# A change to a kernel

A Trainium2 kernel in Tile. Each change is traced through the code before it is run; then its result is given, and at the end why.

## The inputs

From the reference program:

~~~python
kernel_name = 'mk_xattn_ffn_d4_seqx_r8_c1eb67'
~~~

The reference program's inputs, by name, type and shape:

~~~text
x: float32 [4, 256, 256]
ctx_2048: float32 [4, 1601, 256]
pos_BxS2: int32 [4, 1601]
itok_BxS_4096_4607: int32 [4, 256]
L0_xattn_W_qkv: float32 [768, 256]
L0_xattn_W_o: float32 [256, 256]
L0_xattn_beta_q: float32 []
L0_xattn_beta_k: float32 []
L0_xattn_gate: float32 []
L0_xattn_log_tau: float32 []
L0_ffn_W1: float32 [8, 256, 512]
L0_ffn_b1: float32 [8, 512]
L0_ffn_W2: float32 [8, 512, 512]
L0_ffn_b2: float32 [8, 512]
L0_ffn_W3: float32 [8, 512, 256]
L0_ffn_b3: float32 [8, 256]
L0_ffn_Wg: float32 [256, 8]
L0_ffn_bg: float32 [8]
L1_xattn_Wq: float32 [2048, 256]
L1_xattn_Wk: float32 [512, 256]
L1_xattn_Wv: float32 [512, 256]
L1_xattn_Wo: float32 [256, 2048]
L1_xattn_q_norm_w: float32 [128]
L1_xattn_k_norm_w: float32 [128]
L1_ffn_weight: float32 [256, 256]
L1_ffn_scale_weight: float32 [256]
L1_ffn_bias: float32 [256]
L2_xattn_q_w: float32 [256, 256]
L2_xattn_q_b: float32 [256]
L2_xattn_k_w: float32 [256, 256]
L2_xattn_k_b: float32 [256]
L2_xattn_v_w: float32 [256, 256]
L2_xattn_v_b: float32 [256]
L2_xattn_k_img_w: float32 [256, 256]
L2_xattn_k_img_b: float32 [256]
L2_xattn_v_img_w: float32 [256, 256]
L2_xattn_v_img_b: float32 [256]
L2_xattn_o_w: float32 [256, 256]
L2_xattn_o_b: float32 [256]
L2_xattn_norm_q_w: float32 [256]
L2_xattn_norm_k_w: float32 [256]
L2_xattn_norm_k_img_w: float32 [256]
L2_ffn_Wg: float32 [256, 8]
L2_ffn_W1: float32 [8, 256, 352]
L2_ffn_W3: float32 [8, 256, 352]
L2_ffn_W2: float32 [8, 352, 256]
L2_ffn_sw1: float32 [256, 352]
L2_ffn_sw3: float32 [256, 352]
L2_ffn_sw2: float32 [352, 256]
L3_xattn_Wq: float32 [256, 2048]
L3_xattn_Wk: float32 [256, 512]
L3_xattn_Wv: float32 [256, 512]
L3_xattn_Wo: float32 [2048, 256]
L3_xattn_q_norm_w: float32 [128]
L3_xattn_k_norm_w: float32 [128]
L3_ffn_w_gate: float32 [256, 8]
L3_ffn_w_gate_up: float32 [8, 256, 256]
L3_ffn_w_down: float32 [8, 128, 256]
L3_ffn_w_sh_gate_up: float32 [256, 1024]
L3_ffn_w_sh_down: float32 [512, 256]
~~~

## The kernel

This version passes the check below. Parts that the changes do not touch are left out, as marked.

~~~python
import math
from contextlib import ExitStack, contextmanager
import concourse.bass as bass
import concourse.tile as tile
from concourse import mybir
from concourse._compat import with_exitstack
from concourse.masks import make_identity, make_upper_triangular
F32 = mybir.dt.float32
I32 = mybir.dt.int32
AF = mybir.ActivationFunctionType
ALU = mybir.AluOpType
AX = mybir.AxisListType
P = 128
B = 4
S = 256
D = 256
NC_ = 2
NJ = B * S // P
NCTX = 1601
IMG = 257
TXT = NCTX - IMG
E = 8
TOPK0 = 54
KVH, GRP, HD = 4, 4, 128
NH2, HD2 = 16, 16
# ... lines 26 to 29 left out
CAP = B * S // E
# ... lines 31 to 42 left out
def kernel_body(ctx: ExitStack, tc: tile.TileContext, A, out: bass.AP):
    nc = tc.nc
    pp = ctx.enter_context(tc.tile_pool(name="persist", bufs=1))
    sm = ctx.enter_context(tc.tile_pool(name="small", bufs=4))
    pools = {}
    def ps_tile(shape, tag):
        return pools["ps"].tile(shape, F32, tag=tag, name=tag, bufs=pools[tag])
    def ps_sc():
        return ps_tile([P, 2, 512], "sc")
    def ps_tr():
        return ps_tile([P, 512], "tr")
    def ps_acc():
        return ps_tile([P, 512], "acc")
    def small(shape, tag, bufs=4):
        return sm.tile(shape, F32, tag=tag, name=tag, bufs=bufs)
    @contextmanager
    def rings(n, **banks):
        pools.update(banks or dict(sc=2, tr=2, acc=2))
        with ExitStack() as st:
            for k, bufs, space in (("w", n, "SB"), ("c", 1, "SB"), ("ps", 2, bass.MemoryType.PSUM)):
                if bufs:
                    pools[k] = st.enter_context(
                        tc.tile_pool(name=k + "pool", bufs=bufs, space=getattr(bass.MemoryType, space))
                    )
            yield
    def wslot():
        return pools["w"].tile([P, 4096], F32, tag="w", name="w")
    turn = [0]
    def evac(o, i, engines="av"):
        e = engines[turn[0] % len(engines)]
        turn[0] += 1
        if e == "v":
            nc.vector.tensor_copy(o, i)
        else:
            nc.scalar.copy(o, i)
    X = []
    for j in range(NJ):
        xj = pp.tile([P, D], F32, tag=f"x{j}", name=f"x{j}")
        nc.sync.dma_start(xj, A["x"][j * P : (j + 1) * P, :])
        X.append(xj)
    ident = pp.tile([P, P], F32, tag="ident", name="ident")
    make_identity(nc, ident)
    mhalf = pp.tile([P, E], F32, tag="mhalf", name="mhalf")
    nc.gpsimd.memset(mhalf, -0.5)
    revi = pp.tile([P, E], F32, tag="revi", name="revi")
    nc.gpsimd.iota(revi, [[-1, E]], base=E, channel_multiplier=0, allow_small_or_imprecise_dtypes=True)
    cst = pp.tile([P, 72], F32, tag="cst", name="cst")
    nc.sync.dma_start(cst, A["consts"])
    hmask, invf = cst[:, 0:8], cst[:, 8:72]
    def rsqrt(dst, src, mul, eps, n, k):
        t = small([P, E], "rsq_t")
        nc.vector.tensor_scalar(t[:n, :k], src, mul, eps, ALU.mult, ALU.add)
        nc.gpsimd.tensor_tensor(dst, t[:n, :k], mhalf[:n, :k], ALU.pow)
# ... lines 96 to 102 stand in the diff
                for tt in range(2):
                    j = hf * 4 + pr * 2 + tt
                    st = small([P, 6], "bnst")
                    nc.vector.bn_stats(st, X[j])
                    mv = small([P, 2], "bnmv")
                    nc.vector.bn_aggr(mv, st)
                    rstd = small([P, 1], "rstd")
                    rsqrt(rstd, mv[:, 1:2], 1.0, 1e-5, P, 1)
                    xl = nat[j] if nat is not None else small([P, D], "xl", 2)
                    nc.vector.tensor_scalar(xl, X[j], mv[:, 0:1], rstd, ALU.subtract, ALU.mult)
                    for c in range(NC_):
                        nc.tensor.transpose(pv[:, c, tt * P : (tt + 1) * P], xl[:, c * P : (c + 1) * P], ident)
                evac(xt[:, :, pr * S : (pr + 1) * S], pv)
            halves.append(xt)
        return halves
    def xtok(xT, j, c):
        return xT[j // 4][:, c, (j % 4) * P : (j % 4 + 1) * P]
    def load_ctxT(b):
        t = pools["c"].tile([P, NC_, NCTX], F32, tag="ctxT", name="ctxT")
        nc.sync.dma_start(t, A["ctxT"][b])
        return t
    def residual(j, ps):
        nc.vector.tensor_tensor(X[j], ps, X[j], ALU.add)
    def bc(ap, n):
        return ap.unsqueeze(2).to_broadcast([P, NJ, n])
    def router(pool, xT, wg, bias=None):
        ps = ps_acc()
        pv = ps[:, 0 : NJ * E].rearrange("p (j e) -> p j e", e=E)
        for j in range(NJ):
            for c in range(NC_):
                nc.tensor.matmul(pv[:, j, :], xtok(xT, j, c), wg[:, c, :], start=(c == 0), stop=(c == NC_ - 1))
        lg = pool.tile([P, NJ, E], F32, tag="lg", name="lg")
        if bias is None:
            nc.vector.tensor_copy(lg, pv)
        else:
            nc.vector.tensor_tensor(lg, pv, bias.unsqueeze(1).to_broadcast([P, NJ, E]), ALU.add)
        mx = small([P, NJ], "rt_mx")
        nc.vector.tensor_reduce(mx, lg, AX.X, ALU.max)
        nc.vector.tensor_tensor(lg, lg, bc(mx, E), ALU.subtract)
        nc.scalar.activation(lg, lg, AF.Exp)
        s = small([P, NJ], "rt_s")
        nc.vector.tensor_reduce(s, lg, AX.X, ALU.add)
        nc.vector.reciprocal(s, s)
        pr = pool.tile([P, NJ, E], F32, tag="probs", name="probs")
        nc.vector.tensor_tensor(pr, lg, bc(s, E), ALU.mult)
        return pr
    def first_max(pool, p, tag):
        mx = small([P, NJ], tag + "_m")
        nc.vector.tensor_reduce(mx, p, AX.X, ALU.max)
        oh = pool.tile([P, NJ, E], F32, tag=tag, name=tag)
        nc.vector.tensor_tensor(oh, p, bc(mx, E), ALU.is_equal)
        nc.vector.tensor_tensor(oh, oh, revi.unsqueeze(1).to_broadcast([P, NJ, E]), ALU.mult)
        w = small([P, NJ], tag + "_w")
        nc.vector.tensor_reduce(w, oh, AX.X, ALU.max)
        nc.vector.tensor_tensor(oh, oh, bc(w, E), ALU.is_equal)
        return mx, oh
    def top2(pool, p):
        m1, o1 = first_max(pool, p, "oh1")
        rest = pool.tile([P, NJ, E], F32, tag="rest", name="rest")
# ... lines 162 to 169 left out
    def topk_attention(xT):
        with (
            tc.tile_pool(name="l0a", bufs=2) as pool,
            tc.tile_pool(name="l0a1", bufs=1) as one,
        ):
            w = wslot()
            nc.sync.dma_start(w[:, 0:1024], A["l0a_w"])
            wq = w[:, 0:512].rearrange("p (c o) -> p c o", c=NC_)
            wo = w[:, 512:1024].rearrange("p (c o) -> p c o", c=NC_)
# ... lines 179 to 192 left out
            ch = chunks(NCTX)
            for b in range(B):
                ctxT = load_ctxT(b)
# ... lines 196 to 201 left out
                QT = pool.tile([P, NC_, S], F32, tag="QT", name="QT")
# ... lines 203 to 212 left out
                PT = pool.tile([P, len(ch), S], F32, tag="PT", name="PT")
                rs = []
                for tt in range(2):
                    sc = pool.tile([P, NCTX], F32, tag="sc", name="sc")
                    for o in range(0, NCTX, 1024):
                        wd = min(1024, NCTX - o)
                        st = ps_sc()
# ... lines 220 to 229 left out
                    work = pool.tile([P, NCTX], F32, tag="work", name="work")
                    src = sc
                    for r in range(rounds):
                        nc.vector.max(m8[:, r, :], src)
                        if r < rounds - 1:
                            nc.vector.match_replace(work, m8[:, r, :], src, LOWEST)
                            src = work
# ... lines 237 to 247 left out
                OT = pool.tile([P, NC_, S], F32, tag="OT", name="OT")
# ... lines 249 to 279 left out
    def dense_moe(xT, tabs):
        with (
            tc.tile_pool(name="l0f", bufs=2) as pool,
            tc.tile_pool(name="l0f1", bufs=1) as one,
        ):
# ... lines 285 to 293 left out
            _, _, comb = top2(one, probs)
# ... lines 295 to 325 left out
    def rope_tables(pool, tabs):
        nch = tabs[0].shape[1] - S // P
# ... lines 328 to 368 left out
    def gqa(xT, key, tabs=None):
        rope = tabs is not None
        ch = chunks(NCTX + (S if rope else 0))
        nch = len(ch)
        lead = S // P if rope else 0
        W = nch * 32
        lens = [sum(max(0, min(32, n - 32 * r)) for _, n in ch) for r in range(4)]
        pairs = [ch[i : i + 2] for i in range(0, nch, 2)]
        units = B * KVH
        steps = [(u, tt, pr) for u in range(units) for tt in range(2) for pr in range(2)]
        ET = mybir.EngineType
        with (
            tc.tile_pool(name=key, bufs=2) as pool,
            tc.tile_pool(name=key + "1", bufs=1) as one,
            tc.manual_schedule(engines={ET.PE, ET.Activation, ET.DVE, ET.Pool}),
        ):
# ... lines 385 to 398 left out
            def at(slot, phase, *fs):
                todo.setdefault((slot, phase), []).extend(fs)
            def weights(u):
                kv = u % KVH
                w = pool.tile([P, 1536], F32, tag="w", name="w")
                wo = pool.tile([P, GRP, D], F32, tag="wo", name="wo", bufs=3)
                wq = w[:, 0:1024].rearrange("p (c o) -> p c o", c=NC_)
                wkv = w[:, 1024:1536].rearrange("p (c o) -> p c o", c=NC_)
                for t, n in ((wkv, "_wkv"), (wq, "_wq")):
                    nc.sync.dma_start(t, A[key + n].rearrange("p (c h o) -> p c h o", c=NC_, h=KVH)[:, :, kv, :])
                nc.sync.dma_start(wo, A[key + "_wo"].rearrange("p (k h o) -> p k h o", k=KVH, h=GRP)[:, kv])
                state[u] = dict(wq=wq, wkv=wkv, wo=wo)
            def produce_keys(u, g, t):
                b = u // KVH
                pair = pairs[g]
# ... lines 414 to 418 left out
                def fetch():
                    if c0 >= lead:
                        v["x"] = pool.tile([P, NC_, 2 * P], F32, tag="cx", name="cx", bufs=4)
                        nc.sync.dma_start(v["x"][:, :, 0 : m * n], A["ctxT"][b, :, :, o : o + m * n])
                    if rope:
                        v["tab"] = pool.tile([P, 2, 2, HD], F32, tag="tab", name="tab", bufs=4)
                        nc.sync.dma_start(v["tab"][:, 0:m], tabs[b][:, c0 : c0 + m])
                def project():
                    st = state[u]
                    if g == 0:
                        st["KT"] = pool.tile([P, 4, W], F32, tag="KT", name="KT")
                        st["V"] = pool.tile([P, nch, HD], F32, tag="V", name="V", bufs=3)
# ... lines 431 to 437 left out
                def norm():
                    sq = pool.tile([P, HD], F32, tag="sq", name="sq", bufs=1)
                    ss = small([P, 2], "ss")
                    for i in range(m):
                        nc.scalar.activation(sq[:n], v["ps"][:n, i, 0:HD], AF.Square, accum_out=ss[:n, i : i + 1])
                    v["rs"] = small([P, 2], "rs")
                    rsqrt(v["rs"][:n, :m], ss[:n, :m], 1.0 / HD, 1e-6, n, m)
                    evac(state[u]["V"][:n, c0 : c0 + m, :], v["ps"][:n, :m, HD:])
                def scale():
                    v["k"] = pool.tile([P, 2, HD], F32, tag="nk", name="nk", bufs=4)
                    for i in range(m):
                        nc.scalar.activation(
                            v["k"][:n, i, :], v["ps"][:n, i, 0:HD], AF.Copy, scale=v["rs"][:n, i : i + 1]
                        )
                def rotate():
                    turn_heads(v["k"][:n, :m], v["tab"][:n, 0:m, 0], v["tab"][:n, 0:m, 1], n, m)
                def transpose():
                    v["tr"] = ps_tr()
                    for i in range(m):
                        nc.tensor.transpose(v["tr"][:, i * P : i * P + n], v["k"][:n, i, :], ident[:n, :n])
                def out():
                    KT, tr = state[u]["KT"], v["tr"]
                    if n == P:
                        evac(
                            KT[:, :, c0 * 32 : (c0 + m) * 32].rearrange("p r (k i) -> p k r i", k=m),
                            tr[:, 0 : m * P].rearrange("p (k r i) -> p k r i", k=m, r=4),
                        )
                    else:
                        for r in range(-(-n // 32)):
                            k = min(32, n - 32 * r)
                            evac(KT[:, r, c0 * 32 : c0 * 32 + k], tr[:, r * 32 : r * 32 + k])
# ... lines 469 to 477 left out
            def begin(t, project, norm, scale, rotate, transpose, out):
                at(t, "pe", project)
                at(t + 1, "early", norm)
                at(t + 1, "late", scale)
                if rope:
                    at(t + 2, "early", rotate)
                at(t + 2 + rope, "pe", transpose)
                at(t + 3 + rope, "early", out)
            def produce_queries(u, tt, t):
                b = u // KVH
                v = {}
                def fetch():
                    if rope:
                        v["tab"] = pool.tile([P, 2, HD], F32, tag="tabq", name="tabq")
                        nc.sync.dma_start(v["tab"], tabs[b][:, nch + tt])
                def project():
                    if tt == 0:
                        state[u]["QT"] = pool.tile([P, 2, GRP * P], F32, tag="QT", name="QT")
                    v["ps"] = ps_tr()
                    for c in range(NC_):
                        nc.tensor.matmul(
                            v["ps"], xtok(xT, b * 2 + tt, c), state[u]["wq"][:, c, :], start=(c == 0), stop=(c == NC_ - 1)
                        )
                    v["ps"] = v["ps"].rearrange("p (g o) -> p g o", g=GRP)
                def norm():
                    sq = pool.tile([P, GRP, HD], F32, tag="sqq", name="sqq", bufs=1)
                    nc.scalar.activation(sq, v["ps"], AF.Square)
                    ss = small([P, 4], "ssq", 2)
                    nc.vector.tensor_reduce(ss, sq, AX.X, ALU.add)
                    v["rs"] = small([P, 4], "rsq", 2)
                    rsqrt(v["rs"], ss, 1.0 / HD, 1e-6, P, GRP)
                def scale():
# ... lines 510 to 522 left out
                def transpose():
                    v["tr"] = ps_tr()
                    for g in range(GRP):
                        nc.tensor.transpose(v["tr"][:, g * P : (g + 1) * P], v["q"][:, g, :], ident)
                def out():
                    evac(state[u]["QT"][:, tt, :], v["tr"])
                at(t - 3, "early", fetch)
                begin(t, project, norm, scale, rotate, transpose, out)
            def scores(i, q):
                u, tt, pr = steps[i]
                st = state[u]
# ... lines 534 to 536 left out
                if q % 2 == 0:
                    pes.append(pool.tile([P, 4, W], F32, tag="pe", name="pe", bufs=4))
# ... lines 539 to 551 left out
                def rest():
                    for sc, w, top, s in made:
                        nc.vector.tensor_reduce(top, sc, AX.X, ALU.max, negate=True)
                        nc.scalar.activation(w, sc, AF.Exp, bias=top, accum_out=s)
                return rest
            def combine(i):
# ... lines 558 to 560 left out
                def turn():
                    tr = ps_tr()
                    for k in range(2):
                        nc.tensor.transpose(tr[0:8, k * P : (k + 1) * P], ms[:, k, :], ident)
                    v["m"], v["s"] = (tr[0:8, k * P : (k + 1) * P].rearrange("p (r t) -> p r t", r=4) for k in range(2))
# ... lines 566 to 571 left out
                def total():
                    fs = small([P, 4, 32], "fs", 2)[0:8]
# ... lines 574 to 578 left out
                    nc.tensor.transpose(v["tr"][:, 0:8], v["f"].rearrange("p r t -> p (r t)"), ident[0:8, 0:8])
                def scale(g):
                    if g == 0:
                        v["fac"] = small([P, 8], "fac", 2)
                        nc.vector.tensor_copy(v["fac"], v["tr"][:, 0:8])
                    for a in range(4):
                        w = pes[g][:, a, :]
                        nc.gpsimd.tensor_scalar(w, w, v["fac"][:, g * 4 + a : g * 4 + a + 1], 1.0, ALU.mult, ALU.mult)
                def blocks(g):
                    if g == 0:
                        state[steps[i]] = pool.tile([P, nch, 2 * P], F32, tag="PT", name="PT")
# ... lines 590 to 600 left out
            def values(i):
                u, tt, pr = steps[i]
# ... lines 603 to 605 left out
                def part(q):
                    if q == 0:
                        v["ps"] = ps_acc()
                    V, PT = state[u]["V"], state[steps[i]]
# ... lines 610 to 614 left out
                def out():
                    if pr == 0:
                        state["OT"] = pool.tile([P, GRP * P], F32, tag="OT", name="OT")
                    evac(state["OT"][:, pr * 2 * P : (pr + 1) * 2 * P], v["ps"][:, 0 : 2 * P])
                    del state[steps[i]]
                def project():
                    v["ps"] = ps_tr()
                    for g in range(GRP):
                        nc.tensor.matmul(
                            v["ps"][:, :D], state["OT"][:, g * P : (g + 1) * P], state[u]["wo"][:, g, :],
                            start=(g == 0), stop=(g == GRP - 1),
                        )
                for q in range(4):
                    at(t + q, "pe", lambda q=q: part(q))
                at(t + 4, "early", out)
                if pr:
                    at(t + 4, "pe", project)
                    at(t + 5, "early", lambda: residual(j, v["ps"][:, :D]))
            weights(0)
            weights(1)
            for u in range(units):
                t0 = 16 * (u - 1) - 4 if u else -13
                n = len(pairs) + 2
                if u > 1:
                    at(t0 - 3, "early", lambda u=u: weights(u))
                for g in range(n):
                    t = t0 + (g // 2 if u == 0 else g * 12 // n)
                    if g < 2:
                        produce_queries(u, g, t)
                    else:
                        produce_keys(u, g - 2, t)
            end = 4 * len(steps) + 7
            for t in range(-16, end):
                i, q = divmod(t + 4, 4)
                rest = scores(i, q) if 0 <= i < len(steps) else None
                if q == 0 and 1 <= i <= len(steps):
                    combine(i - 1)
                    values(i - 1)
                for phase in ("early", "mid", "late", "last", "pe"):
                    if phase == "mid" and rest:
                        rest()
                    for f in todo.pop((t, phase), ()):
                        f()
            if todo:
                raise ValueError("work left over")
    def linear(xT):
        with tc.tile_pool(name="l1f", bufs=1) as one:
            w = wslot()
            nc.sync.dma_start(w[:, 0:512], A["l1f_w"])
            wt = w[:, 0:512].rearrange("p (c o) -> p c o", c=NC_)
            sb = one.tile([P, 2, D], F32, tag="sb", name="sb")
            nc.sync.dma_start(sb, A["l1f_sb"].partition_broadcast(P))
            ws = one.tile([P, NC_, D], F32, tag="ws", name="ws")
            nc.vector.tensor_tensor(ws, wt, sb[:, 0, :].unsqueeze(1).to_broadcast([P, NC_, D]), ALU.mult)
            for j in range(NJ):
                ps = ps_acc()
                for c in range(NC_):
                    nc.tensor.matmul(ps[:, :D], xtok(xT, j, c), ws[:, c, :], start=(c == 0), stop=(c == NC_ - 1))
                nc.gpsimd.tensor_tensor(X[j], X[j], sb[:, 1, :], ALU.add)
                residual(j, ps[:, :D])
# ... lines 675 to 689 stand in the diff
            wtx = w[:, 0:1024].rearrange("p (c o) -> p c o", c=NC_)
# ... lines 691 to 729 stand in the diff
                nc.scalar.activation(sq[:n], src, AF.Square, accum_out=ss[:n])
# ... lines 731 to 913 stand in the diff
        gv = g[:n, :wd]
        if len(dst.shape) == 3:
            gv = gv.rearrange("p (c t) -> p c t", c=dst.shape[1])
        nc.scalar.activation(gv, psg, AF.Silu)
        nc.vector.tensor_tensor(dst, psu, gv, ALU.mult)
    def capacity_moe(xT, nat):
        with (
            tc.tile_pool(name="l2f", bufs=2) as pool,
            tc.tile_pool(name="l2f1", bufs=1) as one,
        ):
            wg = one.tile([P, NC_, E], F32, tag="wg", name="wg")
            nc.sync.dma_start(wg, A["l2f_wg"])
            shw = wslot()
            nc.sync.dma_start(shw[:, 0:2176], A["l2f_sw"])
            def views(w):
                return (
                    w[:, 0 : 2 * H2].rearrange("p (c h) -> p c h", c=2),
                    w[:, 2 * H2 : 4 * H2].rearrange("p (c h) -> p c h", c=2),
                    w[:, 4 * H2 : 4 * H2 + 3 * D].rearrange("p (c h) -> p c h", c=3),
                )
            tri = one.tile([P, P], F32, tag="tri", name="tri")
            make_upper_triangular(nc, tri, val=1.0, diag=True)
            ones = one.tile([P, P], F32, tag="ones", name="ones")
            nc.gpsimd.memset(ones, 1.0)
            slot = one.tile([P, CAP], F32, tag="slot", name="slot")
            nc.gpsimd.iota(slot, [[1, CAP]], base=0, channel_multiplier=0, allow_small_or_imprecise_dtypes=True)
            probs = router(one, xT, wg)
            gate, oh = first_max(one, probs, "oh1")
            ps = ps_acc()
# ... lines 943 to 946 left out
            place = one.tile([P, NJ, E], F32, tag="place", name="place")
            nc.vector.tensor_tensor(place, pv, oh, ALU.mult)
            nc.vector.tensor_scalar_add(place, place, -1.0)
            seat = one.tile([P, NJ, E, CAP], F32, tag="seat", name="seat")
            for j in range(NJ):
                nc.vector.tensor_tensor(
                    seat[:, j], slot.unsqueeze(1).to_broadcast([P, E, CAP]),
                    place[:, j, :].unsqueeze(2).to_broadcast([P, E, CAP]), ALU.is_equal,
                )
            xd = one.tile([P, NC_, E * CAP], F32, tag="xd", name="xd")
            for c in range(NC_):
                for k in range(2):
                    ps = ps_acc()
# ... lines 960 to 965 left out
                    evac(xd[:, c, k * 512 : (k + 1) * 512], ps)
# ... lines 967 to 1006 left out
            for j in range(NJ):
                sT = pool.tile([P, E, P], F32, tag="sT", name="sT")
                for k in range(2):
                    tr = ps_tr()
# ... lines 1011 to 1017 left out
    def shared_moe(xT):
        with (
            tc.tile_pool(name="l3f", bufs=2) as pool,
            tc.tile_pool(name="l3f1", bufs=1) as one,
# ... lines 1022 to 1081 left out
    with rings(3):
        with tc.tile_pool(name="nat", bufs=1) as natp:
# ... lines 1084 to 1095 left out
def _layout(np, a):
# ... lines 1097 to 1120 left out
    for key, name in (("l1a", "L1_xattn_"), ("l3a", "L3_xattn_")):
        g = lambda k: a[name + k]
        wq, wk, wv, wo = (g(k).T if key == "l1a" else g(k) for k in ("Wq", "Wk", "Wv", "Wo"))
        r[key + "_wq"] = _fold(np, wq)
        kv = np.stack([wk.reshape(D, KVH, HD), wv.reshape(D, KVH, HD)], 2)
# ... lines 1126 to 1164 left out
~~~

## The check

Each version is built for the chip and then run in the instruction-level simulator with its race detector on. The run must end, and the outputs must be finite and agree with the reference within bounds. A version can fail by a data race, a semaphore race, a deadlock, NaN or inf, wrong values, a read of memory that it has not written, or a refusal by the build. The simulator fills memory that was never written with NaN and refuses most reads of bytes that still belong to an earlier tile. Tile gives a tile its slot at its first write; tiles of one tag take their slots in the order in which the code first writes them, while other ready work may be reordered; a deadlock over slots is found when the kernel is built.

## Change 1, to the kernel above

~~~diff
--- before.py
+++ after.py
@@ -96,7 +96,7 @@
     def layernorm(nat=None):
         halves = []
         for hf in range(2):
-            xt = pp.tile([P, NC_, 512], F32, tag="xlnT", name="xlnT", bufs=3)
+            xt = pp.tile([P, NC_, 512], F32, tag="xlnT", name="xlnT", bufs=2)
             for pr in range(2):
                 ps = ps_tr()
                 pv = ps.rearrange("p (c t) -> p c t", c=NC_)
@@ -675,15 +675,19 @@
     def image_text(xT):
         ch = chunks(NCTX)
         nch = len(ch)
+        pairs = [ch[i : i + 2] for i in range(0, nch, 2)]
         mixed = TXT // P
         half = TXT - mixed * P
         G4 = NH2 // 4
         VW = HD2 + 1
         SEGS = [(0, 512), (512, 512), (1024, TXT - 1024), (TXT, IMG)]
-        quads = [ch[i : i + 4] for i in range(0, nch, 4)]
+        LEN = 16
+        groups = [(b, g) for b in range(B) for g in range(G4)]
+        ET = mybir.EngineType
         with (
             tc.tile_pool(name="l2a", bufs=2) as pool,
             tc.tile_pool(name="l2a1", bufs=1) as one,
+            tc.manual_schedule(engines={ET.PE, ET.Activation, ET.DVE, ET.Pool}),
         ):
             w = one.tile([P, 3072], F32, tag="w", name="w")
             nc.sync.dma_start(w, A["l2a_w"])
@@ -691,39 +695,39 @@
             wim = w[:, 1024:2048].rearrange("p (c o) -> p c o", c=NC_)
             wq = w[:, 2048:2560].rearrange("p (c o) -> p c o", c=NC_)
             wo = w[:, 2560:3072].rearrange("p (c o) -> p c o", c=NC_)
-            nwk = one.tile([P, 3, D], F32, tag="nwk", name="nwk")
+            kvp = one.tile([P, 3, 3 * D], F32, tag="kvp", name="kvp")
             for kind, lo, hi in ((0, 0, P), (1, 0, half), (1, half, P), (2, 0, P)):
-                src = A["l2a_kvp"][1 if kind == 2 or lo else 0, 2 * D :]
-                nc.sync.dma_start(nwk[lo:hi, kind, :], src.partition_broadcast(hi - lo))
-            kvb = one.tile([2, 2 * D], F32, tag="kvb", name="kvb")
-            nc.sync.dma_start(kvb, A["l2a_kvp"][:, 0 : 2 * D])
-            flags = one.tile([2, 3, P], F32, tag="flags", name="flags")
-            for kind, lo, hi, k in ((0, 0, P, 0), (1, 0, half, 0), (1, half, P, 1), (2, 0, P, 1)):
-                nc.gpsimd.iota(
-                    flags[:, kind, lo:hi], [[0, hi - lo]], base=1 - k, channel_multiplier=2 * k - 1,
-                    allow_small_or_imprecise_dtypes=True,
+                nc.sync.dma_start(
+                    kvp[lo:hi, kind, :], A["l2a_kvp"][1 if kind == 2 or lo else 0].partition_broadcast(hi - lo)
                 )
             qp = one.tile([P, 3, D], F32, tag="qp", name="qp")
             nc.sync.dma_start(qp, A["l2a_qp"].partition_broadcast(P))
-            nc.vector.tensor_scalar_mul(qp[:, 1, :], qp[:, 1, :], HD2**-0.5)
             kpads = []
-            for i, kind in enumerate((0, 0, 1, 2)):
+            for i, kind in enumerate((0, 0, 1, 2, 2)):
                 t = one.tile([P, NH2, 32], F32, tag=f"kpad{i}", name=f"kpad{i}")
-                nc.gpsimd.memset(t, 0.0)
+                nc.vector.memset(t[:, :, HD2:], 0.0)
                 for lo, hi, k in [[(0, P, 0)], [(0, half, 0), (half, P, 1)], [(0, P, 1)]][kind]:
-                    nc.gpsimd.memset(t[lo:hi, :, HD2 + k : HD2 + k + 1], 1.0)
+                    nc.vector.memset(t[lo:hi, :, HD2 + k : HD2 + k + 1], 1.0)
                 kpads.append(t)
             qpads, vbufs = [], []
             for i in range(2):
                 t = one.tile([P, 2, NH2, 32], F32, tag=f"qpad{i}", name=f"qpad{i}")
-                nc.gpsimd.memset(t, 0.0)
+                nc.gpsimd.memset(t[:, :, :, HD2:], 0.0)
                 qpads.append(t)
+            for i in range(2):
                 t = one.tile([P, nch + 1, NH2 * VW + 16], F32, tag=f"vbuf{i}", name=f"vbuf{i}")
-                nc.gpsimd.memset(t, 1.0)
+                nc.gpsimd.memset(t[:, :, NH2 * VW :], 1.0)
+                nc.gpsimd.memset(t[:, :, 0 : NH2 * VW].rearrange("p k (h d) -> p k h d", h=NH2)[:, :, :, HD2], 1.0)
                 nc.gpsimd.memset(t[half:, mixed, :], 0.0)
                 nc.gpsimd.memset(t[:half, nch, :], 0.0)
                 vbufs.append(t)
+            nc.vector.tensor_scalar_mul(qp[:, 1, :], qp[:, 1, :], HD2**-0.5)
             state = {}
+            todo = {}
+            def at(slot, phase, *fs):
+                todo.setdefault((slot, phase), []).extend(fs)
+            def heads(ap):
+                return ap.rearrange("p (h d) -> p h d", h=NH2)
             def rms(src, n):
                 sq = pool.tile([P, D], F32, tag="sq", name="sq", bufs=1)
                 ss = small([P, 1], "ss1")
@@ -731,183 +735,243 @@
                 rs = small([P, 1], "rs1")
                 rsqrt(rs[:n], ss[:n], 1.0 / D, 1e-6, n, 1)
                 return rs
-            def heads(ap):
-                return ap.rearrange("p (h d) -> p h d", h=NH2)
-            def produce(b):
-                ctxT = load_ctxT(b)
-                KT = pool.tile([P, G4, NCTX], F32, tag="KT", name="KT")
-                V, Q = vbufs[b % 2], qpads[b % 2]
-                QT = pool.tile([P, G4, S], F32, tag="QT0", name="QT0")
-                state[b] = (KT, V, Q, QT)
-                for tt in range(2):
-                    ps = ps_tr()
+            def fetch(b):
+                state[b] = dict(
+                    ctxT=load_ctxT(b),
+                    KT=pool.tile([P, G4, NCTX], F32, tag="KT", name="KT"),
+                    QT=pool.tile([P, G4, S], F32, tag="QT0", name="QT0"),
+                )
+            def produce_queries(b, tt, t, bank):
+                Q = qpads[b % 2]
+                v = {}
+                def project():
+                    v["ps"] = bank()
                     for c in range(NC_):
                         nc.tensor.matmul(
-                            ps[:, :D], xtok(xT, b * 2 + tt, c), wq[:, c, :], start=(c == 0), stop=(c == NC_ - 1)
-                        )
-                    kb = pool.tile([P, D], F32, tag="kb", name="kb")
-                    nc.vector.tensor_tensor(kb, ps[:, :D], qp[:, 0, :], ALU.add)
-                    rs = rms(kb, P)
+                            v["ps"][:, :D], xtok(xT, b * 2 + tt, c), wq[:, c, :], start=(c == 0), stop=(c == NC_ - 1)
+                        )
+                def norm():
+                    v["kb"] = pool.tile([P, D], F32, tag="kb", name="kb")
+                    nc.vector.tensor_tensor(v["kb"], v["ps"][:, :D], qp[:, 0, :], ALU.add)
+                    v["rs"] = rms(v["kb"], P)
                     nc.gpsimd.memset(Q[:, tt, :, HD2 : HD2 + 2], 0.0)
+                def scale():
                     nc.vector.scalar_tensor_tensor(
-                        Q[:, tt, :, 0:HD2], heads(kb), rs, heads(qp[:, 1, :]), ALU.mult, ALU.mult
+                        Q[:, tt, :, 0:HD2], heads(v["kb"]), v["rs"], heads(qp[:, 1, :]), ALU.mult, ALU.mult
                     )
-                    yield
-                    tr = ps_tr().rearrange("p (g t) -> p g t", g=G4)
+                def transpose():
+                    v["tr"] = ps_tr().rearrange("p (g t) -> p g t", g=G4)
                     for g in range(G4):
                         nc.tensor.transpose(
-                            tr[:, g, :], Q[:, tt, g * 4 : g * 4 + 4, :].rearrange("p h d -> p (h d)"), ident
-                        )
-                    evac(QT[:, :, tt * P : (tt + 1) * P], tr)
-                for k, (o, n) in enumerate(ch):
-                    kind = (k >= mixed) + (k > mixed)
-                    ps = ps_tr()
+                            v["tr"][:, g, :], Q[:, tt, g * 4 : g * 4 + 4, :].rearrange("p h d -> p (h d)"), ident
+                        )
+                def out():
+                    evac(state[b]["QT"][:, :, tt * P : (tt + 1) * P], v["tr"])
+                begin(t, project, norm, scale, transpose, out)
+            def begin(t, project, norm, scale, transpose, out):
+                at(t, "pe", project)
+                at(t + 1, "early", norm)
+                at(t + 1, "late", scale)
+                at(t + 2, "pe", transpose)
+                at(t + 3, "early", out)
+            def produce_keys(b, k, t, bank):
+                o, n = ch[k]
+                kind = (k >= mixed) + (k > mixed)
+                v = {}
+                def project():
+                    v["ps"] = bank()
                     parts = [[(0, n, wtx)], [(0, half, wtx), (half, n, wim)], [(0, n, wim)]][kind]
                     for lo, hi, wt in parts:
                         for c in range(NC_):
                             nc.tensor.matmul(
-                                ps[lo:hi, :], ctxT[:, c, o + lo : o + hi], wt[:, c, :],
-                                start=(c == 0), stop=False, skip_group_check=True,
+                                v["ps"][lo:hi, :], state[b]["ctxT"][:, c, o + lo : o + hi], wt[:, c, :],
+                                start=(c == 0), stop=(c == NC_ - 1), skip_group_check=True,
                             )
-                    nc.tensor.matmul(ps[:n, :], flags[:, kind, :n], kvb, start=False, stop=True, skip_group_check=True)
-                    kv = pool.tile([P, 2 * D], F32, tag="kv", name="kv")
-                    nc.scalar.copy(kv[:n], ps[:n])
-                    rs = rms(kv[:n, 0:D], n)
-                    kp = kpads[k % 2 if kind == 0 else kind + 1]
+                def norm():
+                    v["kv"] = pool.tile([P, 2 * D], F32, tag="kv", name="kv")
+                    nc.vector.tensor_tensor(v["kv"][:n], v["ps"][:n], kvp[:n, kind, 0 : 2 * D], ALU.add)
+                    v["rs"] = rms(v["kv"][:n, 0:D], n)
+                    for lo, hi, place in [[(0, n, k)], [(0, half, k), (half, n, nch)], [(0, n, k)]][kind]:
+                        vk = vbufs[b % 2][lo:hi, place, 0 : NH2 * VW].rearrange("p (h d) -> p h d", h=NH2)
+                        nc.gpsimd.tensor_copy(vk[:, :, 0:HD2], heads(v["kv"][lo:hi, D : 2 * D]))
+                def scale():
+                    v["kp"] = kpads[(k % 2, 2, 3 + k % 2)[kind]]
                     nc.vector.scalar_tensor_tensor(
-                        kp[:n, :, 0:HD2], heads(kv[:n, 0:D]), rs[:n], heads(nwk[:n, kind, :]), ALU.mult, ALU.mult
+                        v["kp"][:n, :, 0:HD2], heads(v["kv"][:n, 0:D]), v["rs"][:n],
+                        heads(kvp[:n, kind, 2 * D :]), ALU.mult, ALU.mult,
                     )
-                    for lo, hi, at in [[(0, n, k)], [(0, half, k), (half, n, nch)], [(0, n, k)]][kind]:
-                        vk = V[lo:hi, at, 0 : NH2 * VW].rearrange("p (h d) -> p h d", h=NH2)
-                        nc.gpsimd.tensor_copy(vk[:, :, 0:HD2], heads(kv[lo:hi, D : 2 * D]))
-                    yield
-                    tr = ps_tr().rearrange("p (g t) -> p g t", g=G4)
+                def transpose():
+                    v["tr"] = ps_tr().rearrange("p (g t) -> p g t", g=G4)
                     for g in range(G4):
                         nc.tensor.transpose(
-                            tr[:, g, :n], kp[:n, g * 4 : g * 4 + 4, :].rearrange("p h d -> p (h d)"), ident[:n, :n]
-                        )
-                    evac(KT[:, :, o : o + n], tr[:, :, :n])
-            def maxima(b, g):
-                KT, _, Q, QT = state[b]
-                for tt in range(2):
-                    mx = small([P, 4, 3], "mx3")
-                    for s, (o, n) in enumerate(SEGS):
-                        sts = [ps_sc(), ps_sc()]
+                            v["tr"][:, g, :n], v["kp"][:n, g * 4 : g * 4 + 4, :].rearrange("p h d -> p (h d)"),
+                            ident[:n, :n],
+                        )
+                def out():
+                    evac(state[b]["KT"][:, :, o : o + n], v["tr"][:, :, :n])
+                begin(t, project, norm, scale, transpose, out)
+            def maxima(i, m):
+                b, g = groups[i]
+                KT, QT, Q = state[b]["KT"], state[b]["QT"], qpads[b % 2]
+                tt, s, hp = m // 8, m // 2 % 4, 1 - m % 2
+                o, n = SEGS[s]
+                if m % 8 == 0:
+                    state["mx", tt] = small([P, 4, 3], f"mx{tt}", 2)
+                mx = state["mx", tt]
+                st = ps_sc()
+                for j in range(2):
+                    r = slice(64 * hp + 32 * j, 64 * hp + 32 * j + 32)
+                    nc.tensor.matmul(
+                        st[:, j, :n], QT[r, g, tt * P : (tt + 1) * P], KT[r, g, o : o + n], start=True, stop=True
+                    )
+                def rest():
+                    if s < 3:
+                        nc.vector.tensor_reduce(mx[:, 2 * hp : 2 * hp + 2, s], st[:, :, :n], AX.X, ALU.max)
+                    else:
+                        h = g * 4 + 2 * hp
+                        nc.vector.tensor_reduce(Q[:, tt, h : h + 2, HD2 + 1], st[:, :, :n], AX.X, ALU.max, negate=True)
+                    if m % 8 == 7:
+                        nc.vector.tensor_reduce(Q[:, tt, g * 4 : g * 4 + 4, HD2], mx, AX.X, ALU.max, negate=True)
+                return rest
+            def queries(i, t):
+                b, g = groups[i]
+                v = {}
+                def transpose():
+                    v["tr"] = ps_tr()
+                    for tt in range(2):
+                        nc.tensor.transpose(
+                            v["tr"][:, tt * P : (tt + 1) * P],
+                            qpads[b % 2][:, tt, g * 4 : g * 4 + 4, :].rearrange("p h d -> p (h d)"), ident,
+                        )
+                def out():
+                    state["QT", i] = pool.tile([P, S], F32, tag="QT1", name="QT1")
+                    evac(state["QT", i], v["tr"][:, 0:S])
+                at(t, "pe", transpose)
+                at(t + 1, "early", out)
+            def weights(i, k):
+                b, g = groups[i]
+                KT, QT = state[b]["KT"], state["QT", i]
+                c, hp = divmod(k, 2)
+                pair = pairs[c]
+                m, n = len(pair), pair[0][1]
+                st = ps_sc().rearrange("p a (b t) -> p a b t", b=2)
+                for q, (o, _) in enumerate(pair):
+                    for j in range(2):
+                        r = slice(64 * hp + 32 * j, 64 * hp + 32 * j + 32)
+                        nc.tensor.matmul(st[:n, j, q, :], KT[r, g, o : o + n], QT[r, :], start=True, stop=True)
+                if hp == 0:
+                    state["pt", i, c] = pool.tile([P, 4, 2, S], F32, tag="pt", name="pt", bufs=3)
+                pt = state["pt", i, c]
+                def rest():
+                    nc.scalar.activation(pt[:n, 2 * hp : 2 * hp + 2, :m], st[:n, :, :m], AF.Exp)
+                return rest
+            def values(i, c):
+                b, g = groups[i]
+                if c == 0:
+                    state["acc"] = ps_acc().rearrange("p (k t) -> p k t", k=2)
+                acc, V, pt = state["acc"], vbufs[b % 2], state.pop(("pt", i, c))
+                for q, (o, n) in enumerate(pairs[c]):
+                    k = 2 * c + q
+                    kind = (k >= mixed) + (k > mixed)
+                    for a, place in [[(0, k)], [(0, k), (1, nch)], [(1, k)]][kind]:
                         for j in range(4):
-                            r = slice(32 * j, 32 * j + 32)
+                            h = g * 4 + j
                             nc.tensor.matmul(
-                                sts[j // 2][:, j % 2, :n], QT[r, g, tt * P : (tt + 1) * P], KT[r, g, o : o + n],
-                                start=True, stop=True,
+                                acc[32 * j : 32 * j + 32, a, :], V[:n, place, h * VW : h * VW + 32], pt[:n, j, q, :],
+                                start=(k == 0), stop=(k == nch - 1), skip_group_check=True,
                             )
-                        for i, st in enumerate(sts):
-                            if s < 3:
-                                nc.vector.tensor_reduce(mx[:, 2 * i : 2 * i + 2, s], st[:, :, :n], AX.X, ALU.max)
-                            else:
-                                h = g * 4 + 2 * i
-                                nc.vector.tensor_reduce(
-                                    Q[:, tt, h : h + 2, HD2 + 1], st[:, :, :n], AX.X, ALU.max, negate=True
-                                )
-                        yield
-                    nc.vector.tensor_reduce(Q[:, tt, g * 4 : g * 4 + 4, HD2], mx, AX.X, ALU.max, negate=True)
-            def attend(b, g):
-                KT, V, Q, _ = state[b]
-                tr = ps_tr()
-                for tt in range(2):
-                    nc.tensor.transpose(
-                        tr[:, tt * P : (tt + 1) * P], Q[:, tt, g * 4 : g * 4 + 4, :].rearrange("p h d -> p (h d)"), ident
+            def finish(i, t):
+                b, g = groups[i]
+                v = {}
+                def copy():
+                    v["oS"] = pool.tile([P, 512], F32, tag="oS", name="oS", bufs=1)
+                    nc.scalar.copy(v["oS"], state["acc"].rearrange("p k t -> p (k t)"))
+                def transpose():
+                    v["tr"] = ps_tr()
+                    for q in range(4):
+                        nc.tensor.transpose(v["tr"][:, q * P : (q + 1) * P], v["oS"][:, q * P : (q + 1) * P], ident)
+                def divide():
+                    if g == 0:
+                        state["ob"] = pool.tile([P, 2, D], F32, tag="ob", name="ob", bufs=1)
+                    tv = v["tr"].rearrange("p (k t h d) -> p k t h d", k=2, t=2, h=4)
+                    r = small([P, 2, 2, 4], "rz", 2)
+                    t1 = pool.tile([P, 2, 2, 4, HD2], F32, tag="t1", name="t1", bufs=1)
+                    for k in range(2):
+                        nc.vector.reciprocal(r[:, k], tv[:, k, :, :, HD2])
+                    for k in range(2):
+                        nc.vector.tensor_tensor(
+                            t1[:, k], tv[:, k, :, :, 0:HD2], r[:, k].unsqueeze(3).to_broadcast([P, 2, 4, HD2]), ALU.mult
+                        )
+                    nc.vector.tensor_tensor(
+                        state["ob"][:, :, g * 64 : (g + 1) * 64].rearrange("p t (h d) -> p t h d", h=4),
+                        t1[:, 0], t1[:, 1], ALU.add,
                     )
-                QT = pool.tile([P, S], F32, tag="QT1", name="QT1")
-                evac(QT, tr[:, 0:S], "a")
-                acc = ps_acc().rearrange("p (k t) -> p k t", k=2)
-                if g == 0:
-                    state["ob"] = pool.tile([P, 2, D], F32, tag="ob", name="ob", bufs=1)
-                ob = state["ob"]
-                began = set()
-                def values(k0, pt):
-                    for k in range(k0, min(k0 + 2, nch)):
-                        n = ch[k][1]
-                        kind = (k >= mixed) + (k > mixed)
-                        for a, at in [[(0, k)], [(0, k), (1, nch)], [(1, k)]][kind]:
-                            for j in range(4):
-                                h = g * 4 + j
-                                nc.tensor.matmul(
-                                    acc[32 * j : 32 * j + 32, a, :], V[:n, at, h * VW : h * VW + 32], pt[:n, j, k - k0, :],
-                                    start=(j not in began), stop=(k == nch - 1), skip_group_check=True,
-                                )
-                                began.add(j)
-                waiting = None
-                for k0 in range(0, nch, 2):
-                    pair = ch[k0 : k0 + 2]
-                    sts = [ps_sc().rearrange("p a (b t) -> p a b t", b=2) for _ in range(2)]
-                    for i, (o, n) in enumerate(pair):
-                        for j in range(4):
-                            r = slice(32 * j, 32 * j + 32)
-                            nc.tensor.matmul(
-                                sts[j // 2][:n, j % 2, i, :], KT[r, g, o : o + n], QT[r, :], start=True, stop=True
-                            )
-                    pt = pool.tile([P, 4, 2, S], F32, tag="pt", name="pt", bufs=3)
-                    m, n = len(pair), pair[0][1]
-                    for i, st in enumerate(sts):
-                        nc.scalar.activation(pt[:n, 2 * i : 2 * i + 2, :m], st[:n, :, :m], AF.Exp)
-                    yield
-                    if waiting is not None:
-                        values(*waiting)
-                    waiting = (k0, pt)
-                values(*waiting)
-                oS = pool.tile([P, 512], F32, tag="oS", name="oS", bufs=1)
-                nc.scalar.copy(oS, acc.rearrange("p k t -> p (k t)"))
-                yield
-                tr = ps_tr()
-                for i in range(4):
-                    nc.tensor.transpose(tr[:, i * P : (i + 1) * P], oS[:, i * P : (i + 1) * P], ident)
-                tv = tr.rearrange("p (k t h d) -> p k t h d", k=2, t=2, h=4)
-                r = small([P, 2, 2, 4], "rz")
-                t1 = pool.tile([P, 2, 2, 4, HD2], F32, tag="t1", name="t1", bufs=1)
-                for k in range(2):
-                    nc.vector.reciprocal(r[:, k], tv[:, k, :, :, HD2])
-                for k in range(2):
-                    nc.vector.tensor_tensor(
-                        t1[:, k], tv[:, k, :, :, 0:HD2], r[:, k].unsqueeze(3).to_broadcast([P, 2, 4, HD2]), ALU.mult
-                    )
-                nc.vector.tensor_tensor(
-                    ob[:, :, g * 64 : (g + 1) * 64].rearrange("p t (h d) -> p t h d", h=4), t1[:, 0], t1[:, 1], ALU.add
-                )
+                at(t, "early", copy)
+                at(t + 3, "pe", transpose)
+                at(t + 4, "early", divide)
                 if g < G4 - 1:
                     return
-                for tt in range(2):
-                    j = b * 2 + tt
-                    tr = ps_tr()
-                    for c in range(NC_):
-                        nc.tensor.transpose(tr[:, c * P : (c + 1) * P], ob[:, tt, c * P : (c + 1) * P], ident)
-                    oT = pool.tile([P, NC_, P], F32, tag="oT", name="oT", bufs=1)
-                    evac(oT.rearrange("p c t -> p (c t)"), tr[:, 0:S], "a")
-                    yield
-                    ps = ps_tr()
-                    for c in range(NC_):
-                        nc.tensor.matmul(ps[:, :D], oT[:, c, :], wo[:, c, :], start=(c == 0), stop=(c == NC_ - 1))
-                    nc.gpsimd.tensor_tensor(X[j], X[j], qp[:, 2, :], ALU.add)
-                    residual(j, ps[:, :D])
-            for _ in produce(0):
-                pass
-            slots = [(b, g) for b in range(B) for g in range(G4)]
-            for _ in maxima(*slots[0]):
-                pass
-            ahead = iter(())
-            for i, (b, g) in enumerate(slots):
-                if g == 0:
-                    ahead = produce(b + 1) if b + 1 < B else iter(())
-                if g == G4 - 1:
-                    for _ in ahead:
-                        pass
-                nxt = maxima(*slots[i + 1]) if i + 1 < len(slots) else iter(())
-                for n, _ in enumerate(attend(b, g)):
-                    next(nxt, None)
-                    if n == 2:
-                        next(nxt, None)
-                    if n < 6:
-                        next(ahead, None)
-                for _ in nxt:
-                    pass
+                def turn():
+                    v["tr"] = ps_tr()
+                    for tt in range(2):
+                        for c in range(NC_):
+                            k = tt * NC_ + c
+                            nc.tensor.transpose(
+                                v["tr"][:, k * P : (k + 1) * P], state["ob"][:, tt, c * P : (c + 1) * P], ident
+                            )
+                def turned():
+                    v["oT"] = pool.tile([P, 512], F32, tag="oS", name="oT", bufs=1)
+                    evac(v["oT"], v["tr"])
+                    v["oT"] = v["oT"].rearrange("p (t c n) -> p t c n", t=2, c=NC_)
+                def project():
+                    v["ps"] = ps_tr()
+                    for tt in range(2):
+                        for c in range(NC_):
+                            nc.tensor.matmul(
+                                v["ps"][:, tt * D : (tt + 1) * D], v["oT"][:, tt, c, :], wo[:, c, :],
+                                start=(c == 0), stop=(c == NC_ - 1),
+                            )
+                def add():
+                    for tt in range(2):
+                        j = b * 2 + tt
+                        nc.gpsimd.tensor_tensor(X[j], X[j], qp[:, 2, :], ALU.add)
+                        residual(j, v["ps"][:, tt * D : (tt + 1) * D])
+                at(t + 6, "pe", turn)
+                at(t + 7, "early", turned)
+                at(t + 9, "pe", project)
+                at(t + 10, "early", add)
+            first = -30
+            SLOTS = (2, 5, 8, 11, 15)
+            for b in range(B):
+                t0 = LEN * G4 * (b - 1) if b else first
+                at(t0 - 2 if b else t0, "early", lambda b=b: fetch(b))
+                for k in range(nch + 2):
+                    t = t0 + (k // 5 * LEN + SLOTS[k % 5] if b else k)
+                    bank = (lambda: ps_sc()[:, 0, :]) if b == 0 else ps_tr
+                    if k < 2:
+                        produce_queries(b, k, t, bank)
+                    else:
+                        produce_keys(b, k - 2, t, bank)
+            n = len(groups)
+            for i in range(n):
+                queries(i, LEN * i - 2)
+                finish(i, LEN * (i + 1))
+            for t in range(first, LEN * n + 11):
+                rest = []
+                i, m = divmod(t + 2 + LEN, LEN)
+                if 0 <= i < n:
+                    rest.append(maxima(i, m))
+                i, k = divmod(t, LEN)
+                if 0 <= i < n:
+                    if k < 2 * len(pairs):
+                        rest.append(weights(i, k))
+                    if k >= 3 and k % 2:
+                        at(t, "pe", lambda i=i, c=(k - 3) // 2: values(i, c))
+                for phase in ("early", "mid", "late", "pe"):
+                    for f in rest if phase == "mid" else todo.pop((t, phase), ()):
+                        f()
+            if todo:
+                raise ValueError("work left over")
     def gated(pool, dst, psg, psu):
         g = pool.tile([P, 512], F32, tag="gate", name="gate")
         n, wd = dst.shape[0], math.prod(dst.shape[1:])
~~~

### Trace

1. The hunks, in order.
   - `layernorm`: tag `xlnT` goes from 3 slots to 2 (4096 B each per partition).
   - `image_text` head: adds `pairs`, `groups`, `LEN`, and a `manual_schedule` over PE, Activation, DVE and Pool.
   - Constants: `kvp` [P,3,768] replaces `nwk`, `kvb` and `flags`. There are five `kpad` tiles instead of four. Memsets of `kpad`, `qpad` and `vbuf` become partial.
   - Body: the generators become a slot table (`at`, `todo`). It uses PSUM tags `sc`, `tr`, `acc` and pool tags `KT`, `QT0`, `QT1`, `kb`, `kv`, `pt`, `oS` (now also `oT`), `ob`, `t1`, `mx0`, `mx1`.

2. `xlnT`. One `layernorm` call makes two halves. With 2 slots, the next call must wait for every reader of the former halves. Those readers belong to the layer body, traced in full before the next call if the driver alternates them. The driver is left out; no printed body uses two sets at once.

3. Space. `kvp` takes 9216 B against 3072+2048+1536 for the removed tiles, so +2560. One more `kpad` adds 2048. `xlnT` gives back 4096, and `oT` sharing `oS` gives back 1024. The net is about -512 B, with tiny changes in the small pool. No growth.

4. Partial memsets: is any byte read unwritten? With 128-row chunks, 1601 = 12·128+65, so `nch`=13, `mixed`=10, `half`=64.
   - `kpad`: columns 16..31 are set, and columns 0..15 come from `scale` for rows `:n`. The transpose reads `[:n]`.
   - `qpad`: 16..31 are set, 0..15 are written by `scale`.
   - `vbuf`: columns 272..287 and each head's column 16 are set to one. Head 15 reads 255..286, all covered. Place 10 has rows 0..63 from `tensor_copy` and rows 64..127 zeroed; place 13 is the reverse. Place 12 is read only as `V[:65]`. Everything read is written.

5. Key projection. The mixed chunk writes rows 0..63 and 64..127 as separate start/stop groups. The Trainium skill (PSUM) says a first matmul clears bits per bank and written quadrant, so these two do not disturb each other. The bias now comes by `tensor_tensor(v["kv"][:n], v["ps"][:n], kvp[...])`: one PSUM input, on DVE, legal. `stop=(c == NC_ - 1)` replaces the flag matmul. The sum is the same.

6. Are keys ready before `maxima` reads them?
   - b=0: items run at t=-30..-16, with `out` three slots later, the last at -13. `maxima` m=0 is at -18 and needs keys 0..3; key 3 is item 5, out at -22. m=4 at -14 needs key 10 (item 12, -18), out -15. m=6 at -12 needs key 12, out -13.
   - b≥1, t0=64(b-1): `maxima` m=0 at t0+46. Key 10 is item 12 at t0+32+8, out t0+43. Key 11 goes out at t0+46, key 12 (item 14, t0+47) at t0+50. Segment 2 is read at t0+50 and segment 3 at t0+52.
   All are in time, though with only a slot or two to spare.

7. `maxima` to `queries`. For group i, m=15 falls at 16i-3, `mid`; the query transpose is at 16i-2, `pe`; `QT1` is filled at 16i-1; `weights` starts at 16i. `mx` is complete at m%8==7, since m=0..5 of each half cover s=0,1,2 with both hp. The columns `HD2`, `HD2+1` are zeroed in `norm` before the first transpose, and `maxima` for that batch starts later. Correct order.

8. `sc` slots, taking 2. In a steady slot `maxima` and `weights` each write one `sc` and both are read at `mid` of that slot. In the prologue, a projection from t-1 is live while `maxima` at t writes a second; `early` and `mid` read both before the `pe` projection takes one. The last `sc` projection is -16, and `weights` starts at 0. Never three.

9. `tr` slots. Each is written at `pe` and read at the next `early`. Offsets modulo 16: projections 2,5,8,11,15; their transposes 4,7,10,13,1; `queries` 14; `finish` 3,6,9. All differ. In the prologue there is one transpose per slot. No cycle arises on this tag. The `rings` line of this layer is left out, but two banks suffice.

10. Do row tiles share a bank? `maxima` puts j into `st[:, j, :n]`, and `weights` puts j into `st[:n, j, q, :]`; j selects a 2 KiB bank, and both q of one j use one row tile. Within one `st` tile, different row tiles therefore go to different banks.

11. `values`. `weights` k=2c and 2c+1 fill `pt` c; `values` c runs at k=2c+3, so c=0..6 at 3..15. When `pt` c is first written at k=2c, c-3 was consumed at 2c-3; three slots hold. `start=(k == 0)` fires on a=0 only, once per quadrant j. The clear covers the whole bank for that quadrant, so the first a=1 write at chunk 10 overwrites with clear bits, then adds. Same effect as `began`.

12. `acc` and `finish`. The copy is at 16(i+1) `early`, after `values` c=6 at 16i+15 `pe`; the next `state["acc"]` is set at 16(i+1)+3. `oS` is transposed at +3, `oT` reuses the slot at +7 and is read at +9, next `oS` at +16. `ob` is begun with g=0, filled at +4 and turned at +6 for g=3. The last `add` lies at LEN·n+10, inside the range. Nothing is left over.

13. Reuse between batches.
   - `qpads[b % 2]` was last read for b-2 at 64b-82; the new writes begin at 64b-61.
   - `vbufs` were last read at 64b-65; the copies begin after 64b-64.
   - `ctxT` with one slot is loaded at t0-2, long after the last projection of b-1.
   - `kpads`: key k+2 is scaled at t+3 `late`, after key k's transpose at t+2 `pe`; keys 11 and 12 use tiles 4 and 3.
   `KT` and `QT0` with 2 slots follow the same spacing. Every wait points backward in program order, so a fixed order on the four engines has no cycle.

14. Names and operands. `finish` defines its own `turn`, but `evac` uses the outer list `turn`. `c=(k - 3) // 2` is bound in the lambda. GpSimd touches only SBUF here; `divide` takes one PSUM input per DVE instruction.

15. Weighing: no fault was found. The riskiest new access is the partial `vbuf` read past head 15's 17 columns, closed by `memset(t[:, :, NH2 * VW :], 1.0)`. Next is the prologue's third user of `sc`, closed by the `early` and `mid` reads ahead of `pe`. The remaining risk sits in the left-out driver and `rings` lines. The forecast is that the version passes.

Verdict before the run: it passes the check (chance of passing: 82 in 100).

### Result

The version passed the check. It also gave the right result on a Trainium2 chip.

## Why change 1 passed

A near version read memory that it had not written, or went out of bounds:

~~~text
RuntimeError: Attempt to read data for sbuf tensor KT_14494 (id: 2357) accessed memory that's potentially conflicting with
  - QT_11945 (line 495, id: 1916)
~~~

From that version to this one (the hunks that bear on the fault; 5 others are left out):

~~~diff
--- before.py
+++ after.py
@@ -772,7 +772,7 @@
                 at(t, "pe", project)
                 at(t + 1, "early", norm)
-                at(t + 2, "early", scale)
-                at(t + 3, "pe", transpose)
-                at(t + 4, "early", out)
+                at(t + 1, "late", scale)
+                at(t + 2, "pe", transpose)
+                at(t + 3, "early", out)
             def produce_keys(b, k, t, bank):
                 o, n = ch[k]
@@ -936,14 +937,15 @@
                         nc.gpsimd.tensor_tensor(X[j], X[j], qp[:, 2, :], ALU.add)
                         residual(j, v["ps"][:, tt * D : (tt + 1) * D])
-                at(t + 3, "pe", turn)
-                at(t + 4, "early", turned)
-                at(t + 6, "pe", project)
-                at(t + 7, "early", add)
-            first = -18 - 20
+                at(t + 6, "pe", turn)
+                at(t + 7, "early", turned)
+                at(t + 9, "pe", project)
+                at(t + 10, "early", add)
+            first = -30
+            SLOTS = (2, 5, 8, 11, 15)
             for b in range(B):
-                t0 = LEN * G4 * (b - 1) + 1 if b else first
-                at(t0 - 3 if b else t0, "early", lambda b=b: fetch(b))
+                t0 = LEN * G4 * (b - 1) if b else first
+                at(t0 - 2 if b else t0, "early", lambda b=b: fetch(b))
                 for k in range(nch + 2):
-                    t = t0 + (4 * k if b else k)
+                    t = t0 + (k // 5 * LEN + SLOTS[k % 5] if b else k)
                     bank = (lambda: ps_sc()[:, 0, :]) if b == 0 else ps_tr
                     if k < 2:
@@ -966,5 +968,5 @@
                     if k >= 3 and k % 2:
                         at(t, "pe", lambda i=i, c=(k - 3) // 2: values(i, c))
-                for phase in ("early", "mid", "pe"):
+                for phase in ("early", "mid", "late", "pe"):
                     for f in rest if phase == "mid" else todo.pop((t, phase), ()):
                         f()
~~~

The easiest place to break is the gap between a batch's last key transposes and the next group's `maxima`, whose matmuls on `KT` are emitted at the head of a slot, ahead of that slot's "early" work. For b≥1, with t0=64(b-1), `maxima(i, m)` reads segment 2 at t0+50 and segment 3 at t0+52.

Here `SLOTS = (2, 5, 8, 11, 15)` and `at(t + 3, "early", out)` put keys 10, 11 and 12 into `KT` at t0+43, t0+46 and t0+50. All land before their reads.

In the near version, `t = t0 + 4 * k` with t0=64(b-1)+1 and `at(t + 4, "early", out)` wrote them at 64(b-1)+53, +57 and +61. So m=4 at +50 read key 10's columns 1280..1343, and m=6 at +52 read keys 10 to 12, before any write. Batch 0 was safe there: its last `out` was at -20, its first read at -18. Batch 1 took the second `KT` slot, likely bytes of the earlier layer's `QT`, the tile that the message names. That m=4 was the read refused is likely; the message gives no instruction. The rule is in the message and the stated check: the simulator refuses most reads of bytes still belonging to an earlier tile.

The trace in hindsight. Step 6 decided it: it set the `out` slots of keys 3, 10, 11 and 12 against the slots of `maxima` that read them, and the near version's failure lies there, at keys 10 to 12. Step 15 named the `vbuf` pad as riskiest; the near run points instead to the order of step 6, which step 15 omits. Step 2, on `xlnT` with two slots, rested on the left-out driver; the remark on `rings` in step 9 rested on an unseen line too. The pass settles both for this build and run.

To carry over. When a generator order is replaced by a hand-written slot table, compute for every read of a tile the slot of the last write of the columns it covers and the slot of that read, for a later batch as well as the prologue, and count work emitted at the head of a slot as earlier than that slot's phases.
